# A change to a kernel

A Trainium2 kernel in raw Bass. Each change is traced through the code before it is run; then its result is given, and at the end why.

## The inputs

The reference program's inputs, by name, type and shape:

~~~text
L0_attn_hidden_states: float32 [4, 256, 512]
L0_attn_w_q: float32 [512, 4096]
L0_attn_w_k: float32 [512, 1024]
L0_attn_w_v: float32 [512, 1024]
L0_attn_w_o: float32 [4096, 512]
L0_attn_w_lq: float32 [512, 128]
L0_attn_w_lk: float32 [128, 4096]
L0_attn_w_lv: float32 [512, 4096]
L0_attn_w_lo: float32 [4096, 512]
L0_ffn_w12: float32 [1024, 512]
L0_ffn_b12: float32 [1024]
L0_ffn_w3: float32 [512, 512]
L0_ffn_b3: float32 [512]
L1_attn_qkv_w: float32 [512, 1536]
L1_attn_qkv_b: float32 [1536]
L1_attn_out_w: float32 [512, 512]
L1_attn_out_b: float32 [512]
L1_ffn_U1: float32 [512, 128]
L1_ffn_V1: float32 [128, 2752]
L1_ffn_U2: float32 [1376, 128]
L1_ffn_V2: float32 [128, 512]
L1_ffn_b1: float32 [2752]
L1_ffn_b2: float32 [512]
~~~

## The kernel

This version passes the check below. Parts that the changes do not touch are left out, as marked.

~~~python
from contextlib import ExitStack
import numpy as np
import concourse.bass as bass
from concourse import mybir
F32 = mybir.dt.float32
F32R = mybir.dt.float32r
ALU = mybir.AluOpType
ACT = mybir.ActivationFunctionType
P = 128
BATCH, SEQ, DIM = 4, 256, 512
TOKENS = BATCH * SEQ
TILES = TOKENS // P
KC = DIM // P
CH = 512
HI, LO = 0, 1
# ... lines 16 to 18 left out
GH = HEADS0 // KVH
G_CHUNKS = 19
C_K, C_Q, C_LK, C_LVV, C_WO, C_WLO = 0, 1, 5, 6, 11, 15
# ... lines 22 to 25 left out
TURN = [c for s in sorted(SPLIT_AT) for c in SPLIT_AT[s] + SPLIT_LATE.get(s, [])]
OWN = sum(len(c) for s, c in SPLIT_AT.items() if s < SPLIT_FROM)
BEFORE = TURN[OWN:]
# ... lines 29 to 32 left out
M0 = 4
# ... lines 34 to 39 left out
OWN_AHEAD = 5
BESIDE = [(0, 3)] * 7 + [(0, 0), (3, 0)]
# ... lines 42 to 52 left out
TAIL = TURN[:OWN] + [c for c in TURN[OWN:] if c < F0_CHUNKS]
# ... lines 54 to 67 left out
def constants():
# ... lines 69 to 83 left out
    half = D1 // 2
# ... lines 85 to 92 left out
def program(nc, x_in, w_in, table_in, bias_in, rows_in, out):
    ctx = ExitStack()
    with ctx:
        def sem(name):
            return ctx.enter_context(nc.semaphore(name))
# ... lines 98 to 104 left out
        work = sb(ctx, "work", [P, 4, CH])
# ... lines 106 to 113 left out
        W = [sb(ctx, f"W{i}", [P, G_CHUNKS * CH], F32R) for i in (HI, LO)]
# ... lines 115 to 147 left out
        bank = [ctx.enter_context(nc.psum_tensor(f"bank{i}", [P, CH], F32)) for i in range(8)]
# ... lines 149 to 157 left out
        x_written = sem("x_written")
# ... lines 159 to 162 left out
        class Stream:
# ... lines 164 to 192 left out
            def split_hi(self, act, j, dst, g=None):
# ... lines 194 to 196 left out
                nc.scalar.copy(dst[HI], raw[:, s, :]).then_inc(w_hi, 1)
            def split_lo(self, dve, j, dst, g=None):
# ... lines 199 to 201 left out
                nc.vector.tensor_tensor(dst[LO], raw[:, s, :], dst[HI].bitcast(F32),
                                        ALU.subtract).then_inc(w_split, 1)
            def split_lo_pool(self, pool, j, dst):
                pool.wait_ge(w_hi, self.base + j + 1)
                pool.wait_ge(w_split, self.base + j)
                nc.gpsimd.tensor_tensor(dst[LO], raw[:, self.at[j][0], :], dst[HI].bitcast(F32),
                                        ALU.subtract).then_inc(w_split, 1)
            def ready(self, eng, j, g=None):
                turn = 0 if g is None else g
                eng.wait_ge(w_split, self.base + j + 1 + turn * self.n)
# ... lines 212 to 214 left out
        st_lq = Stream(1)
        st_a0 = Stream(len(BEFORE))
        st_loop = Stream(G_CHUNKS, KVH - 1)
        st_tail = Stream(len(TAIL))
# ... lines 219 to 227 left out
        ln_done = sem("ln_done")
        def at_least(eng, s, value):
            if not isinstance(value, int) or value > 0:
                eng.wait_ge(s, value)
        def first_use(function):
            nc.scalar.activation(scratch[:, 1:2], scratch[:, 0:1], function)
        def ln_moments(dve, n, slot, xt):
# ... lines 235 to 239 left out
            nc.vector.tensor_scalar(var_eps[:, slot:slot + 1], mean_var[:, slot, 1:2], EPS, None,
                                    ALU.add).then_inc(ln_var, 1)
        def ln_apply(dve, n, slot, xt, to=None):
# ... lines 243 to 245 left out
            nc.vector.tensor_scalar(work[:, slot, :] if to is None else to, xt, mean_var[:, slot, 0:1],
                                    rstd[:, slot:slot + 1], ALU.subtract, ALU.mult).then_inc(ln_xn, 1)
# ... lines 248 to 251 left out
        def ln_turn(pe, n, slot, b, buffer=work, banks=1):
            pe.wait_ge(ln_xn, n + 1)
            at_least(pe, ln_done, n + 1 - banks)
# ... lines 255 to 260 left out
        def ln_hi_part(act, n, b, dst):
            act.wait_ge(ln_turned, n + 1)
            nc.scalar.copy(dst[HI], turned(b)).then_inc(ln_hi, 1)
        def ln_lo_part(dve, n, b, dst):
            dve.wait_ge(ln_hi, n + 1)
            nc.vector.tensor_tensor(dst[LO], turned(b), dst[HI].bitcast(F32),
                                    ALU.subtract).then_inc(ln_done, 1)
        def xn(i, c, tokens):
            half, at = (xnA, xnB)[tokens.start // CH], tokens.start // CH * CH
            return half[i][:, c, tokens.start - at:tokens.stop - at]
        def xn_tile(t):
            half, at = (xnA, xnB)[t * P // CH], t * P % CH
            return [half[i][:, :, at:at + P] for i in (HI, LO)]
# ... lines 274 to 278 left out
        f_ready = sem("f_ready")
        f_silu = sem("f_silu")
        f_mul = sem("f_mul")
        f_hi = sem("f_hi")
        f_lo = sem("f_lo")
        f_used = sem("f_used")
        f_out = sem("f_out")
# ... lines 286 to 296 stand in the diff
                FFN.m_all += 2 * self.M
                FFN.o_all += TILES
# ... lines 299 to 304 stand in the diff
                self.x_before = x_before
                self.needs = needs
                self.own = own
                self.beside = beside
            def gate_up(self, m, up, c):
                if self.layer == 0:
                    at = (up * M0 + m) * KC * P + c * P
# ... lines 312 to 314 left out
            def down(self, m):
                if self.layer == 0:
                    at = KC * 2 * M0 * P + m * DIM
                    return lambda i: self.w[i][:, at:at + DIM]
                at = KC * P + 2 * M1 * P + m * P
                return lambda i: self.w[i][:, at:at + P]
            def bias(self, m, up):
# ... lines 322 to 328 stand in the diff
                k = min(i // self.M, 1)
                return k, i - k * self.M
# ... lines 331 to 344 stand in the diff
                    return []
                return [(self.ln0 + 4 + t, 4 + t)] if k == 0 else [(self.ln_next + t, t)]
            def turns(self, i, mid=False):
                k, m = self.at(i)
                if k == 0:
                    return [] if mid else [(self.ln0 + 4 + m, 4 + m)]
                if i >= 2 * self.M or m == 0:
# ... lines 352 to 356 left out
            def splits(self, i, late):
                if self.own:
                    if i >= len(BESIDE):
                        return []
                    first = OWN_AHEAD + sum(map(sum, BESIDE[:i])) + late * BESIDE[i][0]
# ... lines 362 to 367 stand in the diff
                k, m = self.at(i)
                if m < self.M - 1:
                    eng.wait_ge(f_used, self.u0 + k * (self.M - 1) + m + 1)
                elif self.layer:
                    eng.wait_ge(pz_ready, self.z0 + 2 + k + 1)
                else:
                    eng.wait_ge(f_out, self.o0 + 4 * k + 4)
            def tensor(self, pe):
                M = self.M
# ... lines 377 to 391 stand in the diff
                        pe.wait_ge(ln_done, self.ln0 + 8)
                    if i < 2 * M:
                        if self.layer and m == 0:
                            pe.wait_ge(pz_lo, self.z0 + k + 1)
                        self.tensor_gate_up(pe, k, m)
# ... lines 397 to 406 stand in the diff
                    if self.layer:
                        for t in self.tiles_out(i):
                            self.tensor_out(pe, 0, t)
                    for n, t in self.ln_tiles(k, m - 2) if self.layer else []:
                        ln_turn(pe, n, t % 2, LNB)
# ... lines 412 to 417 stand in the diff
                                   lambda i: xn(i, c, slice(k * CH, (k + 1) * CH)), c == 0, c == KC - 1)
                last.then_inc(pz_ready, 1)
            def tensor_out(self, pe, k, t):
                o = 4 * k + t
                if t == 0:
                    pe.wait_ge(pz_lo, self.z0 + 2 + k + 1)
                if o >= 3:
                    pe.wait_ge(x_written, self.added(o - 3))
                at = F1_COLS - DIM
                product(bank[self.bank_of(self.o0 + o)][:, :],
                        lambda i: pz[i][:, k, t * P:(t + 1) * P],
                        lambda i: self.w[i][:, at:at + DIM]).then_inc(f_out, 1)
            def tensor_gate_up(self, pe, k, m):
                q = self.m0 + k * self.M + m
                for up in (0, 1):
                    if self.own and k == 0:
                        st_f0a.ready(pe, FIRST.index(up * M0 + m))
                    f = 2 * q + up
                    prev = f - len(RING)
                    if prev >= 0 and prev % 2:
                        pe.wait_ge(f_mul, prev // 2 + 1)
                    elif prev >= 0:
                        pe.wait_ge(f_silu, prev // 2 + 1)
                    dst = bank[RING[f % len(RING)]][:, :]
                    if self.first and q == self.m0 and up == 0:
                        for part in range(2):
                            pe.wait_ge(ln_done, self.ln0 + 2 * part + 2)
                            cols = slice(part * SEQ, (part + 1) * SEQ)
# ... lines 446 to 448 left out
                    elif self.layer == 0:
# ... lines 450 to 456 left out
                    if not self.layer and up == 0:
                        for n, t in self.turns(k * self.M + m, True):
                            ln_turn(pe, n, t % 2, LNB)
            def tensor_down(self, pe, k, m):
                q = self.m0 + k * self.M + m
                pe.wait_ge(f_lo, q + 1)
                first, end = m == 0, m == self.M - 1
                if self.layer == 0:
# ... lines 465 to 468 left out
                    for t in range(4):
                        if first and k == 1:
                            pe.wait_ge(x_written, self.added(t))
# ... lines 472 to 476 left out
                else:
                    if first and k == 1:
                        pe.wait_ge(pz_lo, self.z0 + 3)
# ... lines 480 to 485 left out
            def scalar(self, act):
                M = self.M
# ... lines 488 to 494 left out
                for i in range(2 * M + 1):
                    (k, m), q = self.at(i), self.m0 + i
                    if i > 0:
                        act.wait_ge(f_mul, q)
                        if i > 2:
                            self.consumed(act, i - 3)
                        nc.scalar.copy(self.h[HI][:, (q - 1) % 2, :],
                                       work[:, 2 + (q - 1) % 2, :]).then_inc(f_hi, 1)
                    for z in self.low_rank(i):
# ... lines 504 to 506 left out
                    if i < 2 * M:
                        act.wait_ge(f_ready, 2 * q + 1)
                        at_least(act, f_lo, q - 1)
                        nc.scalar.activation(work[:, 2 + q % 2, :], bank[RING[(2 * q) % 3]][:, :],
                                             ACT.Silu, bias=self.bias(m, 0)).then_inc(f_silu, 1)
                    for n, t in self.ln_tiles(k, m - 3) if self.layer else self.all_turns(i):
                        if k == 1:
                            act.wait_ge(f_ready, 2 * (self.m0 + M))
                        ln_hi_part(act, n, LNB, xn_tile(t))
                    for st, j, dst in self.splits(i, 1):
                        st.split_hi(act, j, dst)
                if self.layer:
                    self.low_rank_hi(act, self.z0 + 3, 1, ZB)
            def low_rank_hi(self, act, z, slot, b):
                act.wait_ge(pz_ready, z + 1)
                nc.scalar.copy(pz[HI][:, slot, :], bank[b][:, :]).then_inc(pz_hi, 1)
            def vector(self, dve):
                M = self.M
                def normalise(n, t, parts):
                    if self.x_before == 0 and n < TILES:
                        dve.wait_ge(x_loaded[t], 16)
                    elif n < self.ln0 + TILES:
                        dve.wait_ge(x_written, self.x_before)
                    else:
                        dve.wait_ge(x_written, self.added(t))
# ... lines 532 to 538 stand in the diff
                                                   ALU.add).then_inc(x_written, 1)
                if self.first:
                    for t in range(4):
                        normalise(self.ln0 + t, t, (ln_moments,))
                        if t > 0:
                            normalise(self.ln0 + t - 1, t - 1, (ln_apply,))
                    ln_lo_part(dve, self.ln0, LNB, xn_tile(0))
                    normalise(self.ln0 + 3, 3, (ln_apply,))
                    for t in range(1, 4):
                        ln_lo_part(dve, self.ln0 + t, LNB + t, xn_tile(t))
                    dve.wait_ge(table_loaded, 32)
                for n, t in [] if self.layer else self.all_turns(0):
# ... lines 551 to 563 stand in the diff
                    if i < 2 * M:
                        dve.wait_ge(f_ready, 2 * q + 2)
                        dve.wait_ge(f_silu, q + 1)
                        w = work[:, 2 + q % 2, :]
                        nc.vector.scalar_tensor_tensor(w, bank[RING[(2 * q + 1) % 3]][:, :],
                                                       self.bias(m, 1), w, ALU.add,
                                                       ALU.mult).then_inc(f_mul, 1)
                    for t in self.tiles_out(i):
                        add(t)
                    if self.layer:
# ... lines 574 to 577 left out
                    if M - 4 <= m < M:
                        t = 4 * k + m - (M - 4)
                        dve.wait_ge(row_loaded, 16 * (self.row_n + 1))
                        dve.wait_ge(ln_xn, self.ln0 + t + 1)
                        nc.vector.scalar_tensor_tensor(x[:, t, :], row[:, :], 0.5, x[:, t, :],
                                                       ALU.mult, ALU.add).then_inc(x_written, 1)
                    for n, t in self.ln_tiles(k, m - 3) if self.layer else self.turns(i):
                        ln_lo_part(dve, n, LNB, xn_tile(t))
# ... lines 586 to 594 stand in the diff
                                        ALU.subtract).then_inc(pz_lo, 1)
            def gpsimd(self, pool):
                if self.first:
                    for t in range(4):
                        ln_power(pool, self.ln0 + t, t % 2)
                    for st, j, dst in self.own[:OWN_AHEAD]:
                        st.split_lo_pool(pool, j, dst)
# ... lines 602 to 607 stand in the diff
                    for st, j, dst in late[:ahead]:
                        st.split_lo_pool(pool, j, dst)
                    for n, t in self.ln_tiles(*self.at(i)) if self.layer else self.all_turns(i + 1):
                        ln_power(pool, n, t % 2)
                    for st, j, dst in late[ahead:]:
                        st.split_lo_pool(pool, j, dst)
        def lot(stream, w, columns):
            return [(stream, j, chunk(w, c)) for j, c in enumerate(columns)]
        X1 = 2 * TILES
# ... lines 617 to 626 stand in the diff
        a_proj = sem("a_proj")
        a_proj_free = sem("a_proj_free")
        a_swapped = sem("a_swapped")
# ... lines 630 to 650 left out
        STEPS0 = BATCH * GH
        FILLS, ROPES = 9, 5
        AHEAD = 3
        class Step:
            def __init__(self, g, s):
                self.g, self.s = g, s
                self.batch, self.h = divmod(s, GH)
                self.first = isinstance(g, int) and g == 0 and s < 1
                self.second = isinstance(g, int) and g == 0 and s < 2
                self.last_group = isinstance(g, int) and g == KVH - 1
                self.heads = not (self.last_group and s >= STEPS0)
                self.queries = not (self.last_group and s >= STEPS0 - 2)
                self.key = self.queries and self.h == GH - 2
                self.tokens = slice(self.batch % BATCH * SEQ, (self.batch % BATCH + 1) * SEQ)
                self.added = 1 + 2 * self.batch + g * (2 * BATCH)
# ... lines 666 to 704 left out
        def weights(pe, st, chunks):
# ... lines 706 to 710 left out
            pe.wait_ge(w_split, stream.base + at + (0 if st.last_group else st.g * G_CHUNKS))
        def a0_latent(pe, i):
            if i == 0:
                pe.wait_ge(ln_done, 12)
                pe.wait_ge(f_mul, 2 * M0 - 1)
                st_lq.ready(pe, 0)
            for c in range(KC):
                at = (C_WO + 3) * CH + c * P
                last = product(bank[LQB[i]][:, :], lambda p: W[p][:, at:at + P],
                               lambda p: xn(p, c, slice(i * CH, (i + 1) * CH)), c == 0, c == KC - 1)
            last.then_inc(a_lq, 1)
        def a0_tensor(pe):
# ... lines 723 to 725 left out
            def other_half():
                pe.wait_ge(ln_done, 16)
                a0_latent(pe, 1)
            pe.wait_ge(f_mul, 2 * M0)
# ... lines 730 to 760 left out
        def a0_values(pe, st, between):
            for i in range(4):
                if st.first and i == 2:
                    between()
                tt, half = divmod(i, 2)
# ... lines 766 to 775 left out
        def a0_tensor_step(pe, st, between):
# ... lines 777 to 807 left out
            def output(k):
                done = st.near(-2)
                n, s = done.inst(k)
                first, end = done.h == 0 and k == 0, done.h == GH - 1 and k == 1
                if first:
                    pe.wait_ge(a_added, done.added)
                pe.wait_ge(a_o_lo, n + 2)
                w = ((C_WLO if k else C_WO) + done.h) * CH
                for tt in range(2):
                    last = product(bank[OUTB[tt]][:, :], lambda p: oT0[p][:, s, tt * P:(tt + 1) * P],
                                   lambda p: W[p][:, w:w + CH], first, end)
# ... lines 819 to 832 left out
            if st.queries and not st.first:
# ... lines 834 to 844 left out
            if st.h == 0 and st.heads:
                if st.s == STEPS0:
                    weights(pe, st, range(C_LVV, C_WO))
                if st.first:
                    st_a0.ready(pe, len(BEFORE) - 1)
                a0_values(pe, st, between)
        def next_norms(st):
# ... lines 852 to 861 stand in the diff
        def a0_scalar(act):
            def latent_hi(i):
                act.wait_ge(a_lq, i + 1)
                nc.scalar.copy(lqT[HI][:, i * CH:(i + 1) * CH], bank[LQB[i]][:, :]).then_inc(a_lq_hi, 1)
# ... lines 866 to 878 left out
            first_use(ACT.Exp)
            tiles_hi((4, 5))
            a0_run(act, lambda st: a0_scalar_step(act, st), other_half)
        def a0_swap(act, st, what):
            n, s = st.rope(what)
            f, fs = st.fill(what)
            cols, half = st.columns(what), P // 2
            act.wait_ge(a_proj, f + 1)
            act.wait_ge(a_rope_lo, n + 1)
            nc.scalar.copy(work[0:half, s, cols], bank[fs][half:P, cols])
            nc.scalar.copy(work[half:P, s, cols], bank[fs][0:half, cols]).then_inc(a_swapped, 1)
        def a0_rope_hi(act, st, what):
            n, s = st.rope(what)
            act.wait_ge(a_rope, n + 1)
            nc.scalar.copy(st.target(what)[HI], work[:, 2 + s, st.columns(what)]).then_inc(a_rope_hi, 1)
        def a0_scalar_step(act, st):
# ... lines 895 to 906 left out
            def result_hi(k):
                n, s = before.inst(k)
                act.wait_ge(a_pv, n + 1)
                nc.scalar.copy(oT0[HI][:, s, :], bank[OB][:, 0:SEQ]).then_inc(a_o_hi, 1)
            turn_of = None if st.last_group else st.g
# ... lines 912 to 919 left out
            if st.heads:
                exponentials(1)
# ... lines 922 to 927 stand in the diff
                a0_rope_hi(act, st, "k")
            if st.queries and not st.first:
                a0_swap(act, st, "q")
            if lagging(st):
                result_hi(1)
            for stream, j, dst in step_splits(st, True):
# ... lines 934 to 941 stand in the diff
                dve.sem_inc(s, n)
            def latent_lo(i):
                dve.wait_ge(a_lq_hi, i + 1)
                cols = slice(i * CH, (i + 1) * CH)
                nc.vector.tensor_tensor(lqT[LO][:, cols], bank[LQB[i]][:, :], lqT[HI][:, cols].bitcast(F32),
                                        ALU.subtract).then_inc(a_lq_lo, 1)
# ... lines 948 to 960 left out
            dve.wait_ge(x_written, X1)
# ... lines 962 to 975 left out
            dve.sem_inc(x_written, 1)
# ... lines 977 to 985 left out
        def a0_rotate(dve, st, what):
# ... lines 987 to 990 left out
            nc.vector.tensor_tensor(work[:, 2 + s, cols], work[:, 2 + s, cols], work[:, s, cols],
                                    ALU.add).then_inc(a_rope, 1)
        def a0_vector_step(dve, st, between):
# ... lines 994 to 1009 left out
            def result_lo(k):
                n, s = before.inst(k)
                dve.wait_ge(a_o_hi, n + 1)
                nc.vector.tensor_tensor(oT0[LO][:, s, :], bank[OB][:, 0:SEQ], oT0[HI][:, s, :].bitcast(F32),
                                        ALU.subtract).then_inc(a_o_lo, 1)
            def values(i):
                tt, half = divmod(i, 2)
# ... lines 1017 to 1047 left out
            if st.h == 1 and not st.second:
                done = st.near(-2)
                for tt in range(2):
                    xt = x[:, 2 * (done.batch % BATCH) + tt, :]
                    dve.wait_ge(a_out, done.added + tt)
                    nc.vector.tensor_tensor(xt, xt, bank[OUTB[tt]][:, :], ALU.add).then_inc(a_added, 1)
# ... lines 1054 to 1082 left out
        def a0_rope_lo(pool, st, what):
# ... lines 1084 to 1086 left out
            nc.gpsimd.tensor_tensor(lo, work[:, 2 + s, st.columns(what)], hi.bitcast(F32),
                                    ALU.subtract).then_inc(a_rope_lo, 1)
# ... lines 1089 to 1108 left out
        b_biased = sem("b_biased")
# ... lines 1110 to 1118 left out
        b_min = sem("b_min")
# ... lines 1120 to 1128 left out
        b_row = sem("b_row")
        b_added = sem("b_added")
        LN1 = 32
        LAST_AT = [20, 20, 21, 22, 23, 24, 25, 26, 27, 28, 29]
        SCORE, PTB, OUT1, FILL = (0, 1, 2, 3), (4, 5), 6, 7
        PER_BATCH = 2 * GR1
        QUADS = BATCH * PER_BATCH
        STEPS1 = QUADS + 1
        SLOTS = 8
        ORING = 6
        PROJ = [(0, 0), (1, 0), (0, 1), (1, 1), (2, 0), (2, 1)]
        PROJ_STEP = {1: 0, 2: 1, 3: 2, 4: 3, 7: 4}
        def fill_of(n):
# ... lines 1142 to 1148 stand in the diff
            if s in (5, 6) and b > 0:
                return ("out", b - 1, s - 5)
            return None
        def norm_of(n):
            b, s = divmod(n, PER_BATCH)
            if n >= QUADS:
                return None
            if b + 1 == BATCH:
                return (b, s) if s < 4 else None
            if s == PER_BATCH - 1 and b + 2 < BATCH:
                return b + 1, 0
            return (b, 1) if s == 0 else None
        def prep_of(n):
            group = n // 2 + 1
            return divmod(group, GR1) if n % 2 == 0 and n + 2 < QUADS else None
        FILL_USES = [("norm", 0, 0)]
        for n in range(QUADS):
            FILL_USES += [fill_of(n)] if fill_of(n) else []
            FILL_USES += [("norm", *norm_of(n))] if norm_of(n) else []
        FILL_USES += [("out", BATCH - 1, 0)]
# ... lines 1169 to 1172 left out
        def fill_released(eng, use):
            at = FILL_USES.index(use)
            if at == 0:
                eng.wait_ge(x_written, X4)
                return
            kind, b, i = FILL_USES[at - 1]
            if kind == "proj":
                eng.wait_ge(b_biased, 6 * b + i + 1)
            elif kind == "norm":
                eng.wait_ge(ln_done, norm_no(b, i) + 1)
# ... lines 1183 to 1193 stand in the diff
            b_tensor_prepare(pe, 0, 0)
            b_tensor_norm(pe, 0, 0)
# ... lines 1196 to 1204 stand in the diff
            dst = proj_bank(b, i)
            for c in range(KC):
                w = c * 3 * DIM + j * DIM
                last = product(dst[:, :], lambda p: xn(p, c, slice(tt * P, (tt + 1) * P)),
                               lambda p: W[p][:, w:w + DIM], c == 0, c == KC - 1)
            last.then_inc(b_proj, 1)
        def b_tensor_prepare(pe, b, g):
            group = GR1 * b + g
            pe.wait_ge(b_rope, rope_no(b, 3) + 1)
            at_least(pe, b_o_lo, group - 1)
# ... lines 1215 to 1220 left out
        def b_tensor_norm(pe, b, i):
            fill_released(pe, ("norm", b, i))
            ln_turn(pe, norm_no(b, i), i % 2, FILL)
        def b_tensor_out(pe, b, tt, dst):
            pe.wait_ge(b_o_lo, GR1 * (b + 1))
            for g in range(GR1):
                w = (KC * 3 + g) * CH
                last = product(dst[:, :], lambda p: oT1[p][:, (GR1 * b + g) % ORING, tt * P:(tt + 1) * P],
                               lambda p: W[p][:, w:w + CH], g == 0, g == GR1 - 1)
            last.then_inc(b_out, 1)
        def rows(j):
            return slice(32 * j, 32 * (j + 1))
        def b_tensor_scores(pe, n):
            group, odd = divmod(n, 2)
            if n == 0:
                pe.wait_ge(b_biased, 4)
            if not odd:
                pe.wait_ge(b_q, group + 1)
            at_least(pe, b_min, 4 * n)
            for qt in range(2):
                cols = slice(qt * P, qt * P + (qt + 1) * P)
                for j in range(4):
                    last = nc.tensor.matmul(bank[SCORE[j]][:, cols],
# ... lines 1244 to 1246 left out
        def b_tensor_step(pe, n):
            def weigh(m):
                group, odd = divmod(m, 2)
                if not odd:
                    pe.wait_ge(b_v, group + 1)
                    at_least(pe, b_o_lo, group)
                    pe.wait_ge(b_q, min(group + 2, QUADS // 2))
# ... lines 1254 to 1258 left out
                                                vz[:, group % 2, odd, tt, 32 * j:32 * (j + 1)],
                                                pt1[:, j, tt * 2 * P:(tt + 2) * P],
                                                start=odd == 0 and tt == 0, stop=odd == 1 and tt == 1)
# ... lines 1262 to 1269 stand in the diff
                    last = nc.tensor.transpose(bank[PTB[j % 2]][:, blk * P:(blk + 1) * P],
                                               s1[:, (4 * m + j) % SLOTS, blk * P:(blk + 1) * P], ident)
                last.then_inc(b_turned, 1)
# ... lines 1273 to 1275 left out
            if fill_of(n):
# ... lines 1277 to 1280 left out
                else:
                    b_tensor_out(pe, b, i, bank[FILL])
            if n >= 1:
                weigh(n - 1)
            if n + 1 < QUADS:
                b_tensor_scores(pe, n + 1)
            if n < QUADS:
# ... lines 1288 to 1293 left out
        def b_scalar(act):
            act.wait_ge(x_written, X4)
            first_use(ACT.Exp)
# ... lines 1297 to 1307 left out
        def b_scalar_norm(act, b, i):
            ln_hi_part(act, norm_no(b, i), FILL, xn_tile(i))
# ... lines 1310 to 1313 left out
        def b_scalar_step(act, n):
            def exponentials(j):
                s = (4 * n + j) % SLOTS
                act.wait_ge(b_min, 4 * n + j + 1)
# ... lines 1318 to 1322 left out
            here, before = n < QUADS, n >= 1
# ... lines 1324 to 1335 left out
            if before and n % 2 == 0:
                group = n // 2 - 1
                act.wait_ge(b_pv, group + 1)
                nc.scalar.copy(oT1[HI][:, group % ORING, :], bank[OUT1][:, 0:SEQ]).then_inc(b_o_hi, 1)
# ... lines 1340 to 1342 left out
            if n == QUADS:
                first_use(ACT.Silu)
            for i in last_splits(n):
                st_f1b.split_hi(act, i, chunk(W, LAST[i]))
# ... lines 1347 to 1350 left out
        def b_vector(dve):
            dve.wait_ge(x_written, X4)
            dve.wait_ge(b_qk_loaded, 16)
            b_vector_biased(dve, 0, 0)
            b_vector_biased(dve, 0, 1)
            b_vector_rotate(dve, 0, 0)
            b_vector_biased(dve, 0, 2)
            b_vector_rotate(dve, 0, 1)
            b_vector_biased(dve, 0, 3)
            b_vector_rotate(dve, 0, 2)
            b_vector_moments(dve, 0, (0, 1))
            b_vector_rotate(dve, 0, 3)
# ... lines 1363 to 1375 stand in the diff
            return ap.rearrange("p (h d) -> p h d", d=D1)
        def angles(kind, tt):
            c = T_R1 + (kind * 2 + tt) * D1
# ... lines 1379 to 1382 left out
        def b_vector_biased(dve, b, i):
            j, _ = PROJ[i]
            dve.wait_ge(b_proj, 6 * b + i + 1)
            if j == 2:
                at_least(dve, b_v, GR1 * b)
            nc.vector.tensor_tensor(projected(b, i), proj_bank(b, i)[:, :], b_qk[:, j * DIM:(j + 1) * DIM] if j < 2 else b_val[:, :],
                                    ALU.add).then_inc(b_biased, 1)
# ... lines 1390 to 1394 left out
        def b_vector_turned(dve, b, i):
            r, to = rope_no(b, i), projected(b, i)
            dve.wait_ge(b_cos, r + 1)
            nc.vector.tensor_tensor(to, to, work[:, 2 + r % 2, :], ALU.add).then_inc(b_rope, 1)
# ... lines 1399 to 1405 left out
        def norm_source(b, i):
            return x[:, i, :] if b + 1 == BATCH else tile_of(b + 1, i)
# ... lines 1408 to 1422 left out
        def b_vector_added(dve, b, tt, src):
            dve.wait_ge(b_out, 2 * b + tt + 1)
            dve.wait_ge(b_row, 2 * b + tt + 1)
            nc.vector.tensor_tensor(tile_of(b, tt), tile_of(b, tt), src[:, :], ALU.add).then_inc(b_added, 1)
        def b_vector_step(dve, n):
            def minima(j):
# ... lines 1429 to 1437 left out
                nc.vector.tensor_tensor_reduce(s1[:, s, P:3 * P], bank[SCORE[j]][:, P:3 * P],
                                               table[:, T_M1 + P:T_M1 + 3 * P],
                                               1.0, 3e38, ALU.add, ALU.min,
                                               b_neg_max[:, s, 1:2]).then_inc(b_min, 1)
# ... lines 1442 to 1473 left out
            if before and n % 2 == 0:
                group = n // 2 - 1
                dve.wait_ge(b_o_hi, group + 1)
                nc.vector.tensor_tensor(oT1[LO][:, group % ORING, :], bank[OUT1][:, 0:SEQ],
                                        oT1[HI][:, group % ORING, :].bitcast(F32),
                                        ALU.subtract).then_inc(b_o_lo, 1)
# ... lines 1480 to 1485 left out
        def b_gpsimd(pool):
            pool.wait_ge(x_written, X4)
# ... lines 1488 to 1497 left out
        def b_sine(pool, b, i):
            (j, tt), r = PROJ[i], rope_no(b, i)
            pool.wait_ge(b_biased, 6 * b + i + 1)
# ... lines 1501 to 1511 left out
        def b_gpsimd_step(pool, n):
# ... lines 1513 to 1521 left out
            def values(g):
                group = GR1 * b + g
                pool.wait_ge(b_biased, 6 * (b + 1))
# ... lines 1525 to 1539 left out
            if n < QUADS and s in (2, 4):
                tt = s // 2 - 1
                nc.gpsimd.tensor_tensor(tile_of(b, tt), tile_of(b, tt), row[:, :], ALU.add).then_inc(b_row, 1)
# ... lines 1543 to 1551 left out
        def _(sp):
# ... lines 1553 to 1578 left out
            sp.wait_ge(x_written, X1)
# ... lines 1580 to 1582 left out
            sp.wait_ge(x_written, X3)
# ... lines 1584 to 1587 left out
            sp.wait_ge(x_written, X4)
# ... lines 1589 to 1592 left out
            sp.wait_ge(x_written, X5)
            sp.dma_start(row[:, :], rows_in[1]).then_inc(row_loaded, 16)
            outr = out.rearrange("(t p) d -> t p d", p=P)
            for t in range(TILES):
                sp.wait_ge(x_written, ffn1b.added(t))
# ... lines 1598 to 1645 left out
def lay_out_weights(a):
# ... lines 1647 to 1665 left out
    for up in range(2):
        part = np.zeros((P, M1 * P), v1.dtype)
# ... lines 1668 to 1675 left out
def lay_out_biases(a):
    b = np.zeros((P, B_ALL), np.float32)
    b[:, B_12:B_12 + 2 * M0] = a["L0_ffn_b12"].reshape(2 * M0, P).T
    for up in range(2):
        part = np.zeros(M1 * P, np.float32)
# ... lines 1681 to 1699 left out
~~~

## The check

Each version is built for the chip and then run in the instruction-level simulator with its race detector on. The run must end, and the outputs must be finite and agree with the reference within bounds. A version can fail by a data race, a semaphore race, a deadlock, NaN or inf, wrong values, a read of memory that it has not written, or a refusal by the build. The simulator fills memory that was never written with NaN and refuses most reads of bytes that still belong to an earlier tile. The race detector takes semaphore waits and drains, with what follows from them, as order. Queue order serves between TensorE's matmuls and transposes, except in the row-tile case below; on another engine it does not order a compute instruction's write after an earlier compute instruction's read, whatever the distance. It also counts as data races, when nothing orders them, two engines on one PSUM bank and 32-partition quadrant, reads included; two matmuls from different row tiles of one tiling mode into one bank and quadrant; and two Pool instructions in which different Q7 cores both read or both write the same 16 partitions, the cores being counted from each operand's start partition. A wait on an engine's compute instruction covers its earlier compute instructions. Most reads of SBUF or PSUM bytes last written under another tensor's name are refused, padding included.

## Change 1, to the kernel above

~~~diff
--- before.py
+++ after.py
@@ -286,11 +286,12 @@
         pz_ready = sem("pz_ready")
         pz_hi = sem("pz_hi")
         pz_lo = sem("pz_lo")
-        RING, LNB, ZB = (0, 1, 2), 3, 4
+        RING, LNB, ZB, FIRST_Z = (0, 1, 2), 3, 4, 2
         class FFN:
             m_all, o_all, u_all, z_all = 0, 0, 0, 0
             def __init__(self, layer, w, h, ln0, next_tiles, x_before, row_n, first, own=(), beside=(),
-                         needs=None):
+                         needs=None, ahead=None, ahead_lo=None):
+                self.ahead, self.ahead_lo = ahead, ahead_lo
                 self.layer, self.w, self.h = layer, w, h
                 self.M = M0 if layer == 0 else M1
                 self.m0, self.o0, self.u0, self.z0 = FFN.m_all, FFN.o_all, FFN.u_all, FFN.z_all
@@ -299,6 +300,8 @@
                 FFN.u_all += 2 * (self.M - 1)
                 FFN.z_all += 4 if layer else 0
                 self.lag = 2 if layer else 1
+                self.early = next_tiles if layer else 4
+                self.late = list(range(self.early, 4))
                 self.out_banks = (4, 5, 6, 7) if layer == 0 else (5, 6, 7)
                 self.ln0, self.ln_next, self.row_n, self.first = ln0, ln0 + TILES, row_n, first
                 self.next_tiles = next_tiles
@@ -322,7 +325,7 @@
                 at = (B_12 + up * M0 + m) if self.layer == 0 else (B_1 + up * M1 + m)
                 return biases[:, at:at + 1]
             def added(self, t):
-                return self.x_before + t // 4 * 8 + 4 + t % 4 + 1
+                return self.x_before + (5 if t < self.early else 9) + t
             def bank_of(self, o):
                 return self.out_banks[(o - self.o0) % len(self.out_banks)]
             def at(self, i):
@@ -331,14 +334,17 @@
             def low_rank(self, i):
                 if not self.layer:
                     return []
-                return {0: [(self.z0, 0, ZB)],
+                return {0: [(self.z0, 0, FIRST_Z)],
                         self.M - 1: [(self.z0 + 1, 1, self.out_banks[0])],
                         self.M + self.lag: [(self.z0 + 2, 0, ZB)]}.get(i, [])
             def tiles_out(self, i):
                 if self.layer:
                     t = i - self.M - self.lag
-                    return [t] if 0 <= t < 4 else []
+                    return [t] if 0 <= t < self.early else []
                 return [0, 1, 2, 3] if i == self.M else []
+            def late_out(self, part):
+                half = len(self.late) // 2
+                return self.late[half:] if part else self.late[:half]
             def ln_tiles(self, k, m):
                 t, odd = (m - 4 * k) // 2, m % 2
                 if t < 0 or odd or t >= (self.next_tiles if k else 4):
@@ -362,6 +368,10 @@
                     return (self.own + self.beside)[first:first + BESIDE[i][late]]
                 if not late:
                     return []
+                if self.layer:
+                    n = i - 9
+                    first = 2 * n if n <= 3 else n + 3
+                    return self.beside[first:first + (2 if n < 3 else 1)] if n >= 0 else []
                 per = -(-len(self.beside) // (2 * self.M))
                 return self.beside[i * per:(i + 1) * per]
             def consumed(self, eng, i):
@@ -377,15 +387,10 @@
                 if self.first:
                     for t in range(4):
                         ln_turn(pe, self.ln0 + t, t % 2, LNB + t, banks=4)
-                if self.layer:
-                    pe.wait_ge(x_written, self.x_before)
                 if not self.first:
                     pe.wait_ge(ln_done, self.ln0 + 4)
                 if self.needs:
                     self.needs[0].ready(pe, self.needs[1])
-                if self.layer:
-                    at_least(pe, pz_lo, self.z0)
-                    self.tensor_low_rank(pe, 0, bank[ZB])
                 for i in range(2 * M + self.lag):
                     k, m = self.at(i)
                     if not self.layer and i == M:
@@ -397,10 +402,13 @@
                     if not self.layer:
                         for n, t in self.turns(i):
                             ln_turn(pe, n, t % 2, LNB)
-                    if self.first and i == 2 * M:
-                        a0_latent(pe, 0)
+                    if self.ahead and i == 2 * M:
+                        self.ahead(pe)
                     if i >= self.lag:
                         self.tensor_down(pe, *divmod(i - self.lag, M))
+                    if self.layer and i >= 2 * M:
+                        for t in self.late_out(i - 2 * M):
+                            self.tensor_out(pe, 0, t)
                     if self.layer and i == M - 2:
                         pe.wait_ge(ln_done, self.ln0 + 8)
                         self.tensor_low_rank(pe, 1, bank[self.out_banks[0]])
@@ -412,6 +420,12 @@
                 if self.layer:
                     for t in range(4):
                         self.tensor_out(pe, 1, t)
+            def tensor_first(self, pe):
+                pe.wait_ge(ln_done, self.ln0 + 4)
+                self.needs[0].ready(pe, 0)
+                self.tensor_low_rank(pe, 0, bank[FIRST_Z])
+            def vector_first(self, dve):
+                self.low_rank_lo(dve, self.z0, 0, FIRST_Z)
             def tensor_low_rank(self, pe, k, to):
                 for c in range(KC):
                     last = product(to[:, :], lambda i: self.w[i][:, c * P:(c + 1) * P],
@@ -532,7 +546,7 @@
                     for part in parts:
                         part(dve, n, t % 2, x[:, t, :])
                 def add(t):
-                    dve.wait_ge(x_written, self.x_before + t // 4 * 8 + 4)
+                    dve.wait_ge(x_written, self.x_before + (4 if t < self.early else 8 + self.early))
                     dve.wait_ge(f_out, self.o0 + t + 1)
                     nc.vector.scalar_tensor_tensor(x[:, t, :], bank[self.bank_of(self.o0 + t)][:, :],
                                                    0.5, x[:, t, :], ALU.mult,
@@ -551,13 +565,15 @@
                     normalise(n, t, (ln_moments, ln_apply))
                 for i in range(2 * M + 1):
                     (k, m), q = self.at(i), self.m0 + i
-                    if i > 0:
+                    if i > 0 and not self.lo_on_pool(i):
                         slot = (q - 1) % 2
                         dve.wait_ge(f_hi, q)
+                        if self.lo_on_pool(i - 1):
+                            dve.wait_ge(f_lo, q - 1)
                         nc.vector.tensor_tensor(self.h[LO][:, slot, :], work[:, 2 + slot, :],
                                                 self.h[HI][:, slot, :].bitcast(F32),
                                                 ALU.subtract).then_inc(f_lo, 1)
-                    for z in self.low_rank(i):
+                    for z in self.low_rank(i) if i else []:
                         self.low_rank_lo(dve, *z)
                     for n, t in [] if self.layer else self.turns(i, True):
                         ln_lo_part(dve, n, LNB, xn_tile(t))
@@ -586,9 +602,17 @@
                     for n, t in [] if self.layer else self.all_turns(i + 1):
                         normalise(n, t, (ln_moments, ln_apply))
                 if self.layer:
+                    for t in self.late_out(0):
+                        add(t)
                     self.low_rank_lo(dve, self.z0 + 3, 1, ZB)
+                    for t in self.late_out(1):
+                        add(t)
+                if self.ahead_lo:
+                    self.ahead_lo(dve)
                 for t in range(4, TILES):
                     add(t)
+            def lo_on_pool(self, i):
+                return self.layer == 1 and 1 <= i <= 8
             def low_rank_lo(self, dve, z, slot, b):
                 dve.wait_ge(pz_hi, z + 1)
                 nc.vector.tensor_tensor(pz[LO][:, slot, :], bank[b][:, :], pz[HI][:, slot, :].bitcast(F32),
@@ -602,6 +626,13 @@
                 for n, t in [] if self.layer else self.all_turns(0):
                     ln_power(pool, n, t % 2)
                 for i in range(2 * self.M + 1):
+                    if self.lo_on_pool(i):
+                        q = self.m0 + i - 1
+                        pool.wait_ge(f_hi, q + 1)
+                        pool.wait_ge(f_lo, q)
+                        nc.gpsimd.tensor_tensor(self.h[LO][:, q % 2, :], work[:, 2 + q % 2, :],
+                                                self.h[HI][:, q % 2, :].bitcast(F32),
+                                                ALU.subtract).then_inc(f_lo, 1)
                     for st, j, dst in self.splits(i, 0):
                         st.split_lo_pool(pool, j, dst)
                     late, ahead = self.splits(i, 1), 1 if self.own else 0
@@ -617,10 +648,13 @@
         X2 = X1 + 1
         X3, X4 = X2 + 2 * TILES, X2 + 4 * TILES
         X5 = X4 + 1
+        def first_low_rank(pe):
+            pe.wait_ge(f_mul, ffn0b.m0 + 2 * M0 - 1)
+            ffn1a.tensor_first(pe)
         ffn0a = FFN(0, WF0, h0, 0, 4, 0, 0, True, lot(st_f0a, WF0, FIRST),
-                    lot(st_lq, W, [C_WO + 3]) + lot(st_a0, W, BEFORE))
+                    lot(st_lq, W, [C_WO + 3]) + lot(st_a0, W, BEFORE), None, lambda pe: a0_latent(pe, 0))
         ffn0b = FFN(0, W, h0, 16, 4, X2, 1, False, (), lot(st_f1a, WF1, range(F1_CHUNKS)),
-                    (st_tail, len(TAIL) - 1))
+                    (st_tail, len(TAIL) - 1), first_low_rank, lambda dve: ffn1a.vector_first(dve))
         ffn1a = FFN(1, WF1, h1, 24, 2, X3, 2, False, (), lot(st_a1, W, range(A1_CHUNKS)),
                     (st_f1a, F1_CHUNKS - 1))
         ffn1b = FFN(1, W, h1, 40, 0, X5, 4, False, (), (), (st_f1b, F1_CHUNKS - 1))
@@ -852,10 +886,10 @@
             first = 2 * (st.s - (STEPS0 - 2))
             return range(first, first + 2) if st.last_group and 0 <= first < 4 else ()
         def next_moments(st):
-            t = st.s - (STEPS0 - 6)
+            t = st.s - (STEPS0 - 8)
             return (t,) if st.last_group and 0 <= t < 4 else ()
         def next_applied(st):
-            t = st.s - (STEPS0 - 5)
+            t = st.s - (STEPS0 - 7)
             return (t,) if st.last_group and 0 <= t < 4 else ()
         def lagging(st):
             return not st.first and not (st.last_group and st.s == STEPS0 + 1)
@@ -922,6 +956,8 @@
             if lagging(st):
                 result_hi(0)
                 turned_out(1)
+            if st.last_group and st.s == STEPS0:
+                first_use(ACT.Silu)
             for stream, j, dst in step_splits(st, False):
                 stream.split_hi(act, j, dst, turn_of)
             if st.key:
@@ -934,8 +970,6 @@
                 stream.split_hi(act, j, dst, turn_of)
             for t in next_norms(st):
                 ln_hi_part(act, 16 + t, t % 2, xn_tile(t))
-            if st.last_group and st.s == STEPS0 - 1:
-                first_use(ACT.Silu)
         def a0_vector(dve):
             for s, n in ((a_proj_free, 2), (a_rope_lo, 2), (a_min, 2), (a_pt, 1), (a_o_lo, 1),
                          (a_added, 1)):
@@ -1142,7 +1176,7 @@
             b, s = divmod(n, PER_BATCH)
             if n >= QUADS:
                 return None
-            if s == 0 and b > 0:
+            if s == 0:
                 return ("proj", b, 5)
             if s in PROJ_STEP and b + 1 < BATCH:
                 return ("proj", b + 1, PROJ_STEP[s])
@@ -1183,11 +1217,11 @@
             else:
                 eng.wait_ge(b_added, 2 * b + i + 1)
         def proj_bank(b, i):
-            return bank[i] if b == 0 else bank[FILL]
+            return bank[i] if b == 0 and i < 5 else bank[FILL]
         def b_tensor(pe):
             pe.wait_ge(f_mul, ffn1b.m0)
             st_a1.ready(pe, A1_CHUNKS - 1)
-            for i in range(6):
+            for i in range(5):
                 if i == 4:
                     pe.wait_ge(x_written, X4)
                 b_tensor_project(pe, 0, i)
@@ -1196,9 +1230,11 @@
             b_tensor_scores(pe, 0)
             for n in range(STEPS1):
                 b_tensor_step(pe, n)
+            pe.wait_ge(b_min, 4 * QUADS)
+            ffn1b.tensor_first(pe)
             fill_released(pe, ("out", BATCH - 1, 0))
             b_tensor_out(pe, BATCH - 1, 0, bank[FILL])
-            b_tensor_out(pe, BATCH - 1, 1, bank[SCORE[0]])
+            b_tensor_out(pe, BATCH - 1, 1, bank[SCORE[3]])
         def b_tensor_project(pe, b, i):
             j, tt = PROJ[i]
             pe.wait_ge(ln_done, LN1 + 2 * b + tt + 1)
@@ -1262,8 +1298,8 @@
                 if odd:
                     last.then_inc(b_pv, 1)
             def turn(m, j):
-                if m == 0 and j < 2:
-                    pe.wait_ge(b_biased, 5 + j)
+                if m == 0 and j == 0:
+                    pe.wait_ge(b_biased, 5)
                 pe.wait_ge(b_norm, 4 * m + j + 1)
                 at_least(pe, b_pt[j % 2], 2 * m + j // 2)
                 for blk in range(3):
@@ -1363,13 +1399,13 @@
             dve.wait_ge(b_val_loaded, 16)
             b_vector_biased(dve, 0, 4)
             b_vector_keys(dve, 0, 0)
-            b_vector_biased(dve, 0, 5)
             b_vector_apply(dve, 0, (0, 1))
             b_vector_norm(dve, 0, 0)
             for n in range(STEPS1):
                 b_vector_step(dve, n)
+            ffn1b.vector_first(dve)
             b_vector_added(dve, BATCH - 1, 0, bank[FILL])
-            b_vector_added(dve, BATCH - 1, 1, bank[SCORE[0]])
+            b_vector_added(dve, BATCH - 1, 1, bank[SCORE[3]])
             dve.wait_ge(b_added, TILES)
             dve.sem_inc(x_written, 1)
         def per_head(ap):
~~~

### Trace

1. Hunks in order.
- FIRST_Z = 2; FFN gains `ahead`, `ahead_lo`, `early`, `late`.
- `added`, `low_rank`, `tiles_out`, `late_out`: `x_written` values, z bank 4 to 2, late output tiles.
- `splits`: layer 1 chunks start at i = 9.
- `tensor`: loses the `x_written`, `pz_lo` waits and first low-rank product; gains `ahead`, late outputs.
- `tensor_first`, `vector_first`: new, bank 2 and pz slot 0.
- `vector`: skips lo parts given to Pool, adds late tiles, calls `ahead_lo`.
- `gpsimd`: eight lo parts per layer-1 FFN, `f_hi`/`f_lo`.
- First attention: norms two steps earlier, Silu first use one step later.
- Second attention: projection (0,5) moves from bank 5 to FILL at step 0; last output moves from bank 0 to bank 3; FFN1b's first low-rank product moves before the last outputs.

2. Sizes. `C_WO`=11 and `C_WLO`=15 give GH = 4, so STEPS0 = 16. `LAST_AT` has 11 entries; F1_COLS = 512+384·M1+512 takes 11 chunks of 512 at M1 = 11. Then m0 is 0, 8, 16, 38, and z0 of the layer-1 FFNs is 0 and 4.

3. Is bank 2 free when FFN0b's `ahead` writes it? FFN0b's f runs 16 to 31; f = 29 is the last with f%3 = 2, q = 14, up = 1, read by the multiply that makes `f_mul` 15. `pe.wait_ge(f_mul, ffn0b.m0 + 2 * M0 - 1)` is 15. The inputs are covered by `ln_done` 28 and chunk 0 of st_f1a, which holds columns 0 to 511. FFN1a's first gate is f = 32, again bank 2, and stands after `pe.wait_ge(pz_lo, self.z0 + k + 1)`. Closed.

4. Does the low-rank handshake cycle? PE raises `pz_ready` to 1, Activation copies at i = 0 of FFN1a, Vector waits `pz_hi` 1 and only then runs add(4..7). Vector's FFN0b loop has already issued its multiplies and lo parts, and Activation's loop asks for nothing from those adds. The start of `scalar`, left out, could ask for `x_written`; the printed lines show no such wait. The same holds for FFN1b.

5. What did PE's removed `x_written` wait protect? Bank 4 holds FFN0b's tile 4 until add(4), and FFN1a's down product enters ZB = 4 at i = 2. It waits `f_lo` 17; Pool's increment waits `f_hi` 17; Activation waits `f_mul` 17; that multiply is in FFN1a's Vector loop, behind add(4..7). Waiting on an engine's compute instruction covers its earlier compute instructions. Bank 5's low-rank product at i = 9 waits `ln_done` ln0+8, also behind the adds. Closed.

6. Pool lo parts. For i = 1 in FFN1a, q = 16: Pool waits `f_hi` 17 and `f_lo` 16, the latter left by Vector at the end of FFN0b. At i = 8 it raises `f_lo` to 24. At i = 9 Vector's q is 25 and `dve.wait_ge(f_lo, q - 1)` asks 24. The two engines' increments are therefore chained, so no wait can be met by different increments. FFN1b repeats this from 38.
The work slot is rewritten by Silu only after `at_least(act, f_lo, q - 1)`, which covers Pool's read two units back; Vector follows through `f_silu`. The h slot is freed by `consumed` before Activation's `f_hi`. Operands are SBUF, with the F32R output and bitcast that `split_lo_pool` uses.

7. Can Pool's new waits block `ln_power`? Power at i follows lo i, which needs the multiply of i-1 and a down product at PE trip i-1. Those belong to Vector trip i-1 and PE's earlier items, so even an apply in Vector trip i finds no cycle.

8. Layer-1 splits: n = 0,1,2 gives chunks 0-1, 2-3, 4-5; n = 3 gives 6, n = 4 gives 7, and n = 13 (i = 22) gives 16. No index repeats or is missed up to 17 chunks; attention needs 16 (12 projections plus 4 outputs). Activation and Pool use the same list.

9. `x_written` totals. FFN1a: four half-row adds, tiles 0 and 1 at 5 and 6, four more to 10, then tile 2 at 11: `added(2)` = 11 and add waits 8+2 = 10. FFN1b: early = 0, eight rows, tile 0 at 9. Layer 0: tile 4 at 13, wait 12. All agree.

10. Late outputs. FFN1b: PE at i = 22 issues tiles 0,1 into banks 5,6; at i = 23, after the last down product, tiles 2,3 into 7,5. Tile 3 waits `added(0)`, made by Vector before its wait for z0+3, so no cycle. Tile 4 waits `pz_lo` z0+4 and `added(1)`. pz slot 0 keeps z0+2 meanwhile, since z0+3 uses slot 1. FFN1a: tile 2 takes bank 7, tile 3 waits `added(0)`. Closed.

11. Earlier first-attention norms. Moments of tiles 0 to 3 now fall at s = 8 to 11, applies at 9 to 12. Batch 0 is added at s = 5 and batch 1 at s = 9, both in the last group, so sources are final. The one-step spacing between moment and apply is kept, so mean_var slots follow the old pattern. The apply target, and the wait before the read, are in lines left out. Silu's first use at s = 16 comes after the last exponentials, since heads end at 15.

12. Projection (0,5). FILL_USES starts norm(0,0), proj(0,5), norm(0,1). The projection waits norm(0,0)'s `ln_done`; norm(0,1) waits `b_biased` 6. Does norm(0,0) destroy its input? It writes xn tile 0, while PROJ[5] = (2,1) reads tile 1; norm(0,1) rewrites tile 1 only after its PE turn, which follows the projection. Bank 4 is released by `b_biased` 5 before turn(0,0). Bank 5 no longer holds a projection, and X4 was waited for at i = 4.
Pool's `values` needs `b_biased` 6, now raised in Vector step 0, after `b_vector_apply`. If Pool's opening called `values(0)` before the norm's power, that would hang; those lines are left out. Later batches already get projection 5 at their step 0.

13. End of second attention. `pe.wait_ge(b_min, 4 * QUADS)` shows every SCORE bank read, so bank 2 may be written. `ln_done` 44 covers norms 40 to 43, whose PE turns stand at steps 24 to 27. st_f1b's first chunk is at step 20, when query chunk 0 is free after projection (3,2) at 19; LAST's order is left out. Outputs then use banks 7 and 3. Bank 3 is next written by FFN1b's `ln_turn`, which waits `ln_xn`, raised behind `b_vector_added` on Vector. f = 77 is bank 2, behind `pz_lo` 5; banks 0 and 1 are covered by the `b_min` wait. ZB = 4 was turned into pt1 before the last weighing, and `b_o_lo` follows it.

14. No fault is shown by the printed lines. The riskiest access is ZB's early reuse after the removed `x_written` wait, closed through `f_lo`, `f_hi` and `f_mul` behind Vector's adds. The residue is hidden order: the opening of `scalar`, Pool's opening in the second attention, and the early apply's target. The forecast is a pass, with a hang or a race there as the main alternatives.

Verdict before the run: it passes the check (chance of passing: 69 in 100).

### Result

The version passed the check. It also gave the right result on a Trainium2 chip.

## Why change 1 passed

A near version failed with a data race:

~~~text
PsumBankConflict: PSUM bank conflict (core 0): DVE READ(bank0) and the earlier PE WRITE(bank0) both use PSUM bank 0, partitions 0-31, and nothing orders them: the earlier instruction is PE instruction #9823 and engine DVE is only synchronized with PE instructions through #9814.
Prior Instruction I-13079 :  PE Matmult out=[dt.float32@bank0_set:[[512, 128], [1, 512]]] in=[dt.float32r@W0_set+8192:[[9728, 128], [1, 512]], dt.float32r@W1_set+640:[[9728, 128], [1, 128]]] start_tensor_calc=False stop_tensor_calc=True tile_size=(128, 128) tile_position=(0, 0)  update:S[f_ready]++1
[cut]
~~~

From that version to this one:

~~~diff
--- before.py
+++ after.py
@@ -1235,5 +1235,5 @@
             fill_released(pe, ("out", BATCH - 1, 0))
             b_tensor_out(pe, BATCH - 1, 0, bank[FILL])
-            b_tensor_out(pe, BATCH - 1, 1, bank[SCORE[0]])
+            b_tensor_out(pe, BATCH - 1, 1, bank[SCORE[3]])
         def b_tensor_project(pe, b, i):
             j, tt = PROJ[i]
@@ -1406,5 +1406,5 @@
             ffn1b.vector_first(dve)
             b_vector_added(dve, BATCH - 1, 0, bank[FILL])
-            b_vector_added(dve, BATCH - 1, 1, bank[SCORE[0]])
+            b_vector_added(dve, BATCH - 1, 1, bank[SCORE[3]])
             dve.wait_ge(b_added, TILES)
             dve.sem_inc(x_written, 1)
~~~

The weak place is the end of the second attention. `b_tensor` now issues `ffn1b.tensor_first(pe)` before the last two output products, and FFN1b's gate and up products follow on the same engine. By RING they use banks 0, 1 and 2; with `ffn1b.m0` = 38 the first is f = 76, bank 1, the next is f = 77, bank 2, and then f = 78, bank 0.

The removed `pe.wait_ge(x_written, self.x_before)` had kept PE behind Vector's last `b_vector_added`. What remains, `pz_lo`, is raised by `ffn1b.vector_first(dve)`, which stands before both `b_vector_added` calls. A last output in bank 0 is therefore not protected from the product at f = 78.

The near version had exactly that: `bank[SCORE[0]]`. Its message pairs a Vector read of bank 0 with a PE matmul that increments `f_ready`, the increment of the FFN products; the one Vector read that the diff moves off bank 0 is in `b_vector_added`, and with it moved the version passed.

`bank[SCORE[3]]` moves the output to bank 3, outside RING. Its next PE user is FFN1b's `ln_turn`, behind `ln_xn`, which Vector raises after those adds. The rule comes from the check and the PSUM page: two engines on one bank and quadrant need an order.

The trace in hindsight. The forecast was right. Step 13 decides it: bank 3 waits through `ln_xn` behind `b_vector_added`. Its closing of "banks 0 and 1 are covered by the `b_min` wait" is correct here, since only score reads remain on them.

Step 8's indices hold: by `first = 2 * n if n <= 3 else n + 3`, n = 4 gives 7 and n = 13 gives 16. Its "attention needs 16" is an inference, since A1_CHUNKS is not printed.

Step 14 ranked bank 4 riskiest, while the near failure lay in step 13's banks. Doubts in steps 4, 11 and 12 rested on left-out lines; the pass settles them for the simulator, and the chip result was right.

To carry over. When a product is hoisted ahead of a previous phase's last outputs and a phase-wide wait is removed, list every PSUM bank still to be read by the late adds and check that the next phase's first writes avoid it or wait for it.
